# A change to a kernel

A Trainium2 kernel in Tile. Each change is traced through the code before it is run; then its result is given, and at the end why.

## The inputs

From the reference program:

~~~python
kernel_name = 'mk_flamingo_gated_d1_seqx_r2_4d1db9'
~~~

The reference program's inputs, by name, type and shape:

~~~text
x: float32 [8, 512, 512]
ctx_1024: float32 [8, 512, 512]
g_xattn: float32 [1]
g_ffn: float32 [1]
L0_xattn_Wq: float32 [512, 512]
L0_xattn_bq: float32 [512]
L0_xattn_Wk: float32 [512, 512]
L0_xattn_bk: float32 [512]
L0_xattn_Wv: float32 [512, 512]
L0_xattn_bv: float32 [512]
L0_xattn_Wo: float32 [512, 512]
L0_xattn_bo: float32 [512]
L0_ffn_Wr: float32 [512, 8]
L0_ffn_br: float32 [8]
L0_ffn_W1: float32 [8, 512, 2048]
L0_ffn_b1: float32 [8, 2048]
L0_ffn_W2: float32 [8, 2048, 512]
L0_ffn_b2: float32 [8, 512]
~~~

## The kernel

This version passes the check below. Lines that stand in the diff are not repeated here, as marked.

~~~python
from contextlib import ExitStack
# ... lines 2 to 10 stand in the diff
AX = mybir.AxisListType
PSUM = bass.MemoryType.PSUM
DRAM = bass.MemoryType.DRAM
P = 128
B, S, D = 8, 512, 512
NH, HD = 16, 32
QH = P // HD
DC = D // P
TT = S // P
NT = B * TT
# ... lines 21 to 33 stand in the diff
    const = ctx.enter_context(tc.tile_pool(name="const", bufs=1))
    keep = ctx.enter_context(tc.tile_pool(name="keep", bufs=1))
    dram = ctx.enter_context(tc.tile_pool(name="dram", bufs=1, space=DRAM))
    ident = const.tile([P, P], F32, name="ident")
    make_identity(nc, ident)
    nhalf = const.tile([P, 1], F32, name="nhalf")
    nc.gpsimd.memset(nhalf, -0.5)
    def rows_of(ap, n, name):
# ... lines 42 to 51 stand in the diff
    nc.scalar.activation(tg_f, tg_f, AF.Tanh)
    br_c = const.tile([E, 1], F32, name="br_c")
# ... lines 54 to 59 stand in the diff
        probs = at.enter_context(tc.tile_pool(name="probs", bufs=2))
        small = at.enter_context(tc.tile_pool(name="small", bufs=4))
        ps_s = at.enter_context(tc.tile_pool(name="ps_s", bufs=2, space=PSUM))
        ps_t = at.enter_context(tc.tile_pool(name="ps_t", bufs=2, space=PSUM))
        ps_p = at.enter_context(tc.tile_pool(name="ps_p", bufs=1, space=PSUM))
        ps_o = at.enter_context(tc.tile_pool(name="ps_o", bufs=1, space=PSUM))
        x_in, ctx_t, xn_t, q_t, k_t, v_s, o_t = {}, {}, {}, {}, {}, {}, {}
        w = {}
        def load_w(n):
            w[n] = wts.tile([P, DC, D], F32, name=f"w{n}")
            nc.sync.dma_start(out=w[n], in_=a[f"W{n}_t"].rearrange("(c p) o -> p c o", p=P))
        def load_ctx(b):
# ... lines 72 to 78 stand in the diff
            t = wts.tile([P, DC], F32, name=f"b{n}")
            nc.sync.dma_start(out=t, in_=a[f"b{n}_t"])
            return t
        stat = {}
        def norm_stats(key, src):
            mv = small.tile([P, 2], F32, name="mv")
            st = small.tile([P, 6], F32, name="bnst")
            nc.vector.bn_stats(st, src)
            nc.vector.bn_aggr(mv, st)
            rstd = small.tile([P, 1], F32, name="rstd")
            nc.vector.tensor_scalar(rstd, mv[:, 1:2], EPS, None, ALU.add)
            nc.gpsimd.tensor_tensor(rstd, rstd, nhalf, ALU.pow)
            stat[key] = (src, mv, rstd)
        def norm_apply(key):
            src, mv, rstd = stat.pop(key)
            xn = probs.tile([P, D], F32, tag="xn", name="xn", bufs=3)
            nc.vector.tensor_scalar(xn, src, mv[:, 0:1], rstd, ALU.subtract, ALU.mult)
            return xn
        def turned(src):
            pt = ps_t.tile([P, DC, P], F32, tag="pt", name="pt")
            for c in range(DC):
                nc.tensor.transpose(pt[:, c, :], src[:, c * P : (c + 1) * P], ident)
            return pt
        rows_n = {}
        def ln1_stats(b, j):
            norm_stats((1, b, j), x_in.pop((1, b, j)))
        def ln1_apply(b, j):
            rows_n[1, b, j] = norm_apply((1, b, j))
        def ln1_turn(b, j):
            if j == 0:
                xn_t[b] = acts.tile([P, DC, S], F32, tag="xn_t", name=f"xn_t{b}")
            pt = turned(rows_n.pop((1, b, j)))
            nc.scalar.copy(xn_t[b][:, :, j * P : (j + 1) * P], pt)
        def ln2_stats(b, j):
            norm_stats((2, b, j), x_in[2, b, j])
# ... lines 114 to 121 stand in the diff
            pt = turned(rows_n.pop((2, b, j)))
            nc.scalar.copy(xt, pt)
            rows_n[3, b, j] = xt
        def route(b, j):
            t = b * TT + j
            xt = rows_n.pop((3, b, j))
            pl = ps_t.tile([P, P], F32, tag="pt", name="pl")
            for c in range(DC):
                nc.tensor.matmul(pl[:E, :], lhsT=wr[:, c, :], rhs=xt[:, c, :], start=(c == 0), stop=(c == DC - 1))
            lt = small.tile([E, P], F32, name="lt")
            nc.scalar.activation(lt, pl[:E, :], AF.Identity, bias=br_c)
            rows_n[4, b, j] = lt
# ... lines 134 to 142 stand in the diff
        def cols(i):
            return slice(i * P, (i + 1) * P)
        def proj_q(b, c):
            ps = group(lambda ic: w["q"][:, ic, cols(c)], lambda ic: xn_t[b][:, ic, :])
            q_t[b, c] = acts.tile([P, S], F32, tag="q_t", name="q_t")
            nc.scalar.activation(q_t[b, c], ps, AF.Identity, bias=bq[:, c : c + 1], scale=SCALE)
        def proj_k(b, c):
            ps = group(lambda ic: w["k"][:, ic, cols(c)], lambda ic: ctx_t[b][:, ic, :])
            k_t[b, c] = acts.tile([P, S], F32, tag="k_t", name="k_t")
            nc.scalar.activation(k_t[b, c], ps, AF.Identity, bias=bk[:, c : c + 1])
        def proj_v(b, j):
            if j == 0:
# ... lines 155 to 164 stand in the diff
            b, c, qc = u
            if qc == 0:
                sums[b, c] = small.tile([P, TT, QH], F32, name="sums", bufs=2)
            ps = [ps_s.tile([P, 2, S], F32, tag="s", name="s") for _ in range(2)]
            for i in range(QH):
                r = slice(i * HD, (i + 1) * HD)
                nc.tensor.matmul(
                    ps[i // 2][:, i % 2, :],
                    lhsT=q_t[b, c][r, cols(qc)],
                    rhs=k_t[b, c][r, :],
                    start=True,
                    stop=True,
                )
            nm = small.tile([P, QH], F32, name="nm")
            for i in range(2):
                nc.vector.tensor_reduce(nm[:, 2 * i : 2 * i + 2], ps[i], AX.X, ALU.max, negate=True)
            return ps, nm
        def soften(u, ps, nm):
            b, c, qc = u
            pr = probs.tile([P, QH, S], F32, tag="pr", name="pr")
            for i in range(QH):
                nc.scalar.activation(
                    pr[:, i, :],
                    ps[i // 2][:, i % 2, :],
                    AF.Exp,
                    bias=nm[:, i : i + 1],
                    accum_out=sums[b, c][:, qc, i : i + 1],
                )
            p_sb[u] = pr
        def turn_heads(u, heads, evict):
            b, c, qc = u
            if qc == 0 and heads[0] == 0:
                p_t[b, c] = [
                    probs.tile([P, TT, S], F32, tag=f"p_t{i}", name=f"p_t{i}", bufs=1) for i in range(QH)
                ]
            for i in heads:
                pt = turned(p_sb[u][:, i, :])
                evict(p_t[b, c][i][:, :, cols(qc)], pt)
        def weighted(b, c):
            if c == 0:
                o_t[b] = acts.tile([P, DC, S], F32, tag="o_t", name=f"o_t{b}")
            rc = small.tile([P, TT, QH], F32, name="rc", bufs=2)
            nc.vector.reciprocal(rc, sums.pop((b, c)))
            wide = small.tile([P, TT, QH, HD], F32, name="wide", bufs=1)
            nc.gpsimd.tensor_copy(wide, rc.unsqueeze(3).to_broadcast([P, TT, QH, HD]))
            po = ps_o.tile([P, S], F32, tag="po", name="po")
            pts = p_t.pop((b, c))
            for kc in range(TT):
                for i in range(QH):
                    h = QH * c + i
                    nc.tensor.matmul(
                        po[i * HD : (i + 1) * HD, :],
                        lhsT=v_s[b][:, kc, h * HD : (h + 1) * HD],
                        rhs=pts[i][:, kc, :],
                        start=(kc == 0),
                        stop=(kc == TT - 1),
                    )
            pt = ps_t.tile([P, TT, P], F32, tag="pt", name="pt_r")
            for qc in range(TT):
                nc.tensor.transpose(pt[:, qc, :], wide[:, qc, :, :].rearrange("p h d -> p (h d)"), ident)
            over = probs.tile([P, S], F32, tag="over", name="over", bufs=1)
            nc.scalar.copy(over, pt.rearrange("p c q -> p (c q)"))
            nc.vector.tensor_tensor(o_t[b][:, c, :], po, over, ALU.mult)
        def on_act(dst, src):
# ... lines 229 to 257 stand in the diff
            if qc == 0:
                if b + 1 < B and c == 0:
                    for j in range(2, TT):
                        load_x(b + 1, j, 1)
# ... lines 262 to 269 stand in the diff
            load_w("q")
            load_ctx(0)
            load_w("k")
            bq = load_bias("q")
            nc.vector.tensor_scalar(bq, bq, SCALE, None, ALU.mult)
            bk = load_bias("k")
            load_w("v")
            bv_b = wts.tile([P, D], F32, name="bv_b")
            nc.sync.dma_start(out=bv_b, in_=a["bv"].partition_broadcast(P))
            load_w("o")
            bo_b = wts.tile([P, D], F32, name="bo_b")
            nc.sync.dma_start(out=bo_b, in_=a["bo"].partition_broadcast(P))
            nc.vector.tensor_scalar(bo_b, bo_b, tg_x, None, ALU.mult)
            for j in range(TT):
                ln1_stats(0, j)
                ln1_apply(0, j)
                ln1_turn(0, j)
            load_ctx(1)
            for j in range(2):
                load_x(1, j, 1)
            proj_q(0, 0)
            proj_k(0, 0)
            units = [(b, c, qc) for b in range(B) for c in range(DC) for qc in range(TT)]
            soften(units[0], *scores(units[0]))
            for j in range(TT):
                proj_v(0, j)
# ... lines 296 to 302 stand in the diff
                if qc:
# ... lines 304 to 495 stand in the diff
                in_=xn_rows[:, :],
                in_offset=bass.IndirectOffsetOnAxis(ap=slots[:m, e, s : s + 1], axis=0),
# ... lines 498 to 526 stand in the diff
    for e in range(E):
        b2 = ex.tile([P, D], F32, tag="b2", name="b2")
        nc.sync.dma_start(out=b2, in_=a["b2"][e].partition_broadcast(P))
        acc = [ps_a.tile([P, D], F32, tag=f"acc{s}", name=f"acc{s}") for s in range(NST)]
        w1 = w2 = None
        pending = None
        def down(hc, h, w2):
            for s, m in enumerate(ROWS):
                nc.tensor.matmul(
                    acc[s][:m, :],
                    lhsT=h[:, s * P : s * P + m],
                    rhs=w2[:, hc % HG, :],
                    start=(hc == 0),
                    stop=(hc == HC - 1),
                )
        for hc in range(HC):
            if hc % HG == 0:
                g0 = hc * P
                w1 = wp.tile([P, DC, HG * P], F32, tag="w1", name="w1")
                nc.sync.dma_start(
                    out=w1, in_=a["W1"][e, :, g0 : g0 + HG * P].rearrange("(c p) h -> p c h", p=P)
                )
                w2 = wp.tile([P, HG, D], F32, tag="w2", name="w2")
# ... lines 550 to 559 stand in the diff
                        lhsT=w1[:, c, (hc % HG) * P : (hc % HG + 1) * P],
                        rhs=xg_t[e][:, c, cols],
                        start=(c == 0),
                        stop=(c == DC - 1),
                    )
                nc.scalar.activation(h[:, cols], ph, AF.Silu, bias=b1[:, e * HC + hc : e * HC + hc + 1])
            if pending is not None:
                down(*pending)
            pending = (hc, h, w2)
            if hc == HC // 2 and e + 1 < E:
                turn(e + 1)
                if e + 2 < E:
                    gather(e + 2)
        down(*pending)
# ... lines 574 to 595 stand in the diff
    from concourse.bass_utils import run_bass_kernel_spmd as run
    g = {k.removeprefix("L0_xattn_").removeprefix("L0_ffn_"): np.asarray(v) for k, v in inputs.items()}
    arrays = {
        "x": g["x"],
        "ctx_t": g["ctx_1024"].transpose(0, 2, 1),
        "g_xattn": g["g_xattn"],
        "g_ffn": g["g_ffn"],
        **{f"W{n}_t": g[f"W{n}"].T for n in "qkvo"},
        "bq_t": g["bq"].reshape(DC, P).T,
        "bk_t": g["bk"].reshape(DC, P).T,
        "bv": g["bv"],
        "bo": g["bo"],
        "Wr": g["Wr"],
        "br": g["br"],
        "W1": g["W1"],
        "b1_t": g["b1"].reshape(E * HC, P).T,
        "W2": g["W2"],
        "b2": g["b2"],
    }
    arrays = {f"in_{k}": np.ascontiguousarray(v) for k, v in arrays.items()}
    nc = bacc.Bacc("TRN2", target_bir_lowering=False, num_devices=1)
    aps = {
# ... lines 618 to 625 stand in the diff
~~~

## The check

Each version is built for the chip and then run in the instruction-level simulator with its race detector on. The run must end, and the outputs must be finite and agree with the reference within bounds. A version can fail by a data race, a semaphore race, a deadlock, NaN or inf, wrong values, a read of memory that it has not written, or a refusal by the build. The simulator fills memory that was never written with NaN and refuses most reads of bytes that still belong to an earlier tile. Tile gives a tile its slot at its first write; tiles of one tag take their slots in the order in which the code first writes them, while other ready work may be reordered; a deadlock over slots is found when the kernel is built.

## Change 1, to the kernel above

~~~diff
--- before.py
+++ after.py
@@ -2,9 +2,10 @@
 import concourse.bass as bass
 import concourse.tile as tile
 from concourse import mybir
-from concourse.masks import make_identity, make_upper_triangular
+from concourse.masks import make_identity
 from concourse._compat import with_exitstack
 F32 = mybir.dt.float32
+BF16 = mybir.dt.bfloat16
 I32 = mybir.dt.int32
 AF = mybir.ActivationFunctionType
 ALU = mybir.AluOpType
@@ -21,13 +22,14 @@
 E, HID = 8, 2048
 HC = HID // P
 CAP = 615
-CAPP = 624
-HALF = CAPP // 2
-ROWS = [P, P, P, P, CAPP - 4 * P]
+HALVES = [slice(0, 308), slice(308, CAP)]
+ROWS = [P, P, P, P, CAP - 4 * P]
 NST = len(ROWS)
 EPS = 1e-5
 SCALE = 1.0 / float(HD) ** 0.5
 TOP_BIT = 29
+TG = NT // 2
+NONE = 1024
 @with_exitstack
 def gated_block(ctx: ExitStack, tc: tile.TileContext, a: dict, out: bass.AP):
     nc = tc.nc
@@ -42,10 +44,10 @@
         t = const.tile([P, n], F32, name=name)
         nc.sync.dma_start(out=t, in_=ap.partition_broadcast(P))
         return t
-    logits = keep.tile([P, E, NT], F32, name="logits")
-    xn_rows = dram.tile([B * S, D], F32, name="xn_rows")
-    x1_rows = dram.tile([B * S, D], F32, name="x1_rows")
-    eo_rows = dram.tile([E * CAPP, D], F32, name="eo_rows")
+    logits = keep.tile([P, NT, E], F32, name="logits")
+    probs_e = keep.tile([P, NT, E], F32, name="probs_e")
+    gate = keep.tile([P, NT, E], F32, name="gate")
+    xn_rows = dram.tile([B * S + P, D + E], F32, name="xn_rows")
     tg_x = rows_of(a["g_xattn"], 1, "tg_x")
     nc.scalar.activation(tg_x, tg_x, AF.Tanh)
     tg_f = rows_of(a["g_ffn"], 1, "tg_f")
@@ -54,6 +56,78 @@
     nc.sync.dma_start(out=br_c, in_=a["br"].rearrange("(e o) -> e o", o=1))
     wr = const.tile([P, DC, E], F32, name="wr")
     nc.sync.dma_start(out=wr, in_=a["Wr"].rearrange("(c p) e -> p c e", p=P))
+    def iota(name, shape, pattern, base=0, per_row=0, dt=F32):
+        t = const.tile(shape, dt, name=name)
+        nc.gpsimd.iota(
+            t, pattern, base=base, channel_multiplier=per_row, allow_small_or_imprecise_dtypes=True
+        )
+        return t
+    e_m8 = iota("e_m8", [P, E], [[1, E]], base=-E)
+    e_m16 = iota("e_m16", [P, E], [[1, E]], base=-2 * E)
+    lane = iota("lane", [P, P], [[1, P]])
+    row_no = iota("row_no", [P, 1], [[0, 1]], per_row=1)
+    tile_no = iota("tile_no", [P, NST], [[1, NST]])
+    tok_tile = iota("tok_tile", [P, 2, TG], [[1, 2], [2, TG]])
+    spare = iota("spare", [P, 1], [[0, 1]], base=B * S, per_row=1)
+    spare_m = iota("spare_m", [P, 1], [[0, 1]], base=-B * S, per_row=-1)
+    at_r = iota("at_r", [P, P], [[0, P]], per_row=1, dt=I32)
+    at_c = iota("at_c", [P, P], [[1, P]], dt=I32)
+    same = const.tile([P, P], BF16, name="same")
+    before = const.tile([P, P], BF16, name="before")
+    nc.vector.tensor_tensor(before, at_r, at_c, ALU.is_lt)
+    for t in (at_r, at_c):
+        nc.vector.tensor_scalar(t, t, 4, None, ALU.logical_shift_right)
+    nc.vector.tensor_tensor(same, at_r, at_c, ALU.is_equal)
+    nc.vector.tensor_tensor(before, before, same, ALU.mult)
+    ones = const.tile([P, 2 * P], F32, name="ones")
+    nc.gpsimd.memset(ones, 1.0)
+    none = const.tile([P, D + E], F32, name="none")
+    nc.gpsimd.memset(none, 0.0)
+    nc.sync.dma_start(out=xn_rows[B * S :, :], in_=none)
+    nc.sync.dma_start(out=out[B * S :, :], in_=none[:, :D])
+    def choose_soft(pool, t0, t1):
+        n = t1 - t0
+        mx = pool.tile([P, n], F32, tag="mx", name="mx")
+        nc.vector.tensor_reduce(mx, logits[:, t0:t1, :], AX.X, ALU.max)
+        pr = probs_e[:, t0:t1, :]
+        nc.vector.tensor_tensor(
+            pr, logits[:, t0:t1, :], mx.unsqueeze(2).to_broadcast([P, n, E]), ALU.subtract
+        )
+        nc.scalar.activation(pr, pr, AF.Exp)
+    def choose(pool, t0, t1):
+        n = t1 - t0
+        shape = [P, n, E]
+        pr = probs_e[:, t0:t1, :]
+        sm = pool.tile([P, n], F32, tag="sm", name="sm")
+        nc.vector.tensor_reduce(sm, pr, AX.X, ALU.add)
+        nc.vector.reciprocal(sm, sm)
+        nc.vector.tensor_tensor(pr, pr, sm.unsqueeze(2).to_broadcast(shape), ALU.mult)
+        def largest(p, k):
+            m = pool.tile([P, n], F32, tag="m", name="m")
+            nc.vector.tensor_reduce(m, p, AX.X, ALU.max)
+            oh = pool.tile(shape, F32, tag=f"oh{k}", name=f"oh{k}")
+            nc.vector.tensor_tensor(oh, p, m.unsqueeze(2).to_broadcast(shape), ALU.is_equal)
+            nc.vector.scalar_tensor_tensor(
+                oh, oh, -float(E), e_m8.unsqueeze(1).to_broadcast(shape), ALU.mult, ALU.add
+            )
+            nc.vector.tensor_reduce(m, oh, AX.X, ALU.min)
+            nc.vector.tensor_tensor(
+                oh, e_m16.unsqueeze(1).to_broadcast(shape), m.unsqueeze(2).to_broadcast(shape), ALU.is_equal
+            )
+            return oh
+        oh0 = largest(pr, 0)
+        rest = pool.tile(shape, F32, tag="rest", name="rest")
+        nc.vector.scalar_tensor_tensor(rest, oh0, -2.0, pr, ALU.mult, ALU.add)
+        oh1 = largest(rest, 1)
+        g = gate[:, t0:t1, :]
+        nc.vector.tensor_tensor(oh0, oh0, oh1, ALU.add)
+        nc.vector.tensor_tensor(g, pr, oh0, ALU.mult)
+        nc.vector.scalar_tensor_tensor(g, oh0, -1.0, g, ALU.add, ALU.add)
+        weight = pool.tile(shape, F32, tag="weight", name="weight")
+        nc.gpsimd.tensor_scalar(weight, pr, tg_f, None, ALU.mult)
+        nc.sync.dma_start(
+            out=xn_rows[t0 * P : t1 * P, D:].rearrange("(j p) e -> p j e", p=P), in_=weight
+        )
     with ExitStack() as at:
         wts = at.enter_context(tc.tile_pool(name="wts", bufs=1))
         acts = at.enter_context(tc.tile_pool(name="acts", bufs=2))
@@ -72,7 +146,7 @@
             ctx_t[b] = acts.tile([P, DC, S], F32, tag="ctx_t", name=f"ctx_t{b}")
             nc.sync.dma_start(out=ctx_t[b], in_=a["ctx_t"][b].rearrange("(c p) s -> p c s", p=P))
         def load_x(b, j, use):
-            t = acts.tile([P, D], F32, tag=f"x_{use}", name=f"x_{use}", bufs=4)
+            t = acts.tile([P, D], F32, tag=f"x_{use}", name=f"x_{use}", bufs=2 + 2 * use)
             nc.sync.dma_start(out=t, in_=a["x"][b, j * P : (j + 1) * P, :])
             x_in[use, b, j] = t
         def load_bias(n):
@@ -114,8 +188,8 @@
         def ln2_apply(b, j):
             t = b * TT + j
             xn = norm_apply((2, b, j))
-            nc.sync.dma_start(out=x1_rows[t * P : (t + 1) * P, :], in_=x_in.pop((2, b, j)))
-            nc.sync.dma_start(out=xn_rows[t * P : (t + 1) * P, :], in_=xn)
+            nc.sync.dma_start(out=out[t * P : (t + 1) * P, :], in_=x_in.pop((2, b, j)))
+            nc.sync.dma_start(out=xn_rows[t * P : (t + 1) * P, :D], in_=xn)
             rows_n[2, b, j] = xn
         def ln2_turn(b, j):
             xt = probs.tile([P, DC, P], F32, tag="xn2_t", name="xn2_t")
@@ -134,9 +208,10 @@
         def route_turn(b, j):
             pl = ps_t.tile([P, E], F32, tag="pt", name="pl_t")
             nc.tensor.transpose(pl, rows_n.pop((4, b, j)), ident[:E, :E])
-            nc.vector.tensor_copy(logits[:, :, b * TT + j], pl)
-        def group(lhs, rhs):
-            ps = ps_p.tile([P, S], F32, tag="pj", name="pj")
+            nc.vector.tensor_copy(logits[:, b * TT + j, :], pl)
+        def group(lhs, rhs, ps=None):
+            if ps is None:
+                ps = ps_p.tile([P, S], F32, tag="pj", name="pj")
             for ic in range(DC):
                 nc.tensor.matmul(ps, lhsT=lhs(ic), rhs=rhs(ic), start=(ic == 0), stop=(ic == DC - 1))
             return ps
@@ -155,10 +230,12 @@
                 v_s[b] = acts.tile([P, TT, D], F32, tag="v_s", name=f"v_s{b}")
             ps = group(lambda ic: ctx_t[b][:, ic, cols(j)], lambda ic: w["v"][:, ic, :])
             nc.vector.tensor_tensor(v_s[b][:, j, :], ps, bv_b, ALU.add)
-        def proj_o(b, j):
+        def add_bo(b, j):
             x = x_in[2, b, j]
             nc.gpsimd.tensor_tensor(x, x, bo_b, ALU.add)
-            ps = group(lambda ic: o_t[b][:, ic, cols(j)], lambda ic: w["o"][:, ic, :])
+        def proj_o(b, j, ps=None):
+            x = x_in[2, b, j]
+            ps = group(lambda ic: o_t[b][:, ic, cols(j)], lambda ic: w["o"][:, ic, :], ps)
             nc.vector.scalar_tensor_tensor(x, ps, tg_x, x, ALU.mult, ALU.add)
         p_sb, p_t, sums, recips = {}, {}, {}, {}
         def scores(u):
@@ -229,29 +306,32 @@
             nc.scalar.copy(dst, src)
         def on_dve(dst, src):
             nc.vector.tensor_copy(dst, src)
-        def tasks(b, c, qc):
-            nb, nc_ = (b, c + 1) if c + 1 < DC else (b + 1, 0)
-            main, more = [], []
-            if qc == 0 and nb < B:
-                main.append((proj_q, nb, nc_))
-            if qc == 1 and nb < B:
-                main.append((proj_k, nb, nc_))
-            if qc == 2 and b + 1 < B:
-                main.append((proj_v, b + 1, c))
-            if qc == 3 and b > 0:
-                main.append((proj_o, b - 1, c))
+        NQ = B * DC
+        main, more = {}, {}
+        def put(table, q, qc, f, *args):
+            table.setdefault((q + qc // TT, qc % TT), []).append((f, *args))
+        def put_ln2(q, qc, b, j):
+            put(more, q - 1, qc, add_bo, b, j)
+            put(main, q, qc, proj_o, b, j)
+            for i, f in enumerate((ln2_stats, ln2_apply, ln2_turn, route, route_turn)):
+                put(more, q, qc + 1 + i, f, b, j)
+            if j == TT - 1:
+                put(more, q, qc + 7, choose_soft, small, b * TT, (b + 1) * TT)
+                put(more, q, qc + 9, choose, small, b * TT, (b + 1) * TT)
+        for q in range(NQ):
+            b, c = divmod(q, DC)
+            if q + 1 < NQ:
+                put(main, q, 0, proj_q, *divmod(q + 1, DC))
+                put(main, q, 1, proj_k, *divmod(q + 1, DC))
             if b + 1 < B:
-                for j in {0: (0,), 1: (1,), 2: (2, 3), 3: ()}[c]:
-                    step = (ln1_stats, ln1_apply, ln1_turn)
-                    if qc < 3:
-                        more.append((step[qc], b + 1, j))
-            pb, pc = (b, c - 1) if c else (b - 1, DC - 1)
-            if pb > 0:
-                more.append(((ln2_stats, ln2_apply, ln2_turn, route)[qc], pb - 1, pc))
-            ppb, ppc = (pb, pc - 1) if pc else (pb - 1, DC - 1)
-            if ppb > 0 and qc == 0:
-                more.append((route_turn, ppb - 1, ppc))
-            return main, more
+                put(main, q, 2, proj_v, b + 1, c)
+                for j in ((0,), (1,), (2, 3), ())[c]:
+                    for i, f in enumerate((ln1_stats, ln1_apply, ln1_turn)):
+                        put(more, q, i, f, b + 1, j)
+                if b:
+                    put_ln2(q, 3, b - 1, c)
+        for j in range(TT):
+            put_ln2(NQ - DC + j // 2, 2 + j % 2, B - 2, j)
         def loads(b, c, qc):
             if qc == 2 and c == 2 and b + 2 < B:
                 load_ctx(b + 2)
@@ -262,8 +342,15 @@
                 if b + 2 < B and c == 3:
                     for j in range(2):
                         load_x(b + 2, j, 1)
-                if b > 0:
-                    load_x(b - 1, c, 2)
+                if c == DC - 1:
+                    load_x(b, 0, 2)
+                    if b == B - 2:
+                        load_x(b, 1, 2)
+                elif b == B - 1 and c == 0:
+                    load_x(b - 1, 2, 2)
+                    load_x(b - 1, 3, 2)
+                elif 0 < b < B - 1:
+                    load_x(b - 1, c + 1, 2)
         with tc.manual_schedule():
             for j in range(TT):
                 load_x(0, j, 1)
@@ -296,7 +383,6 @@
             for n, u in enumerate(units):
                 b, c, qc = u
                 loads(b, c, qc)
-                main, more = tasks(b, c, qc)
                 nxt = units[n + 1] if n + 1 < len(units) else None
                 if nxt:
                     ps, nm = scores(nxt)
@@ -304,192 +390,155 @@
                     turn_heads(u, (0, 1), on_act)
                 if nxt:
                     soften(nxt, ps, nm)
-                for f, *args in main:
+                for f, *args in main.pop((n // TT, qc), ()):
                     f(*args)
                 if qc == 0:
                     if n:
                         weighted(*units[n - 1][:2])
                     turn_heads(u, (0, 1), on_act)
-                for f, *args in more:
+                for f, *args in more.pop((n // TT, qc), ()):
                     f(*args)
                 turn_heads(u, (2, 3), on_dve)
                 p_sb.pop(u)
-            weighted(B - 1, DC - 1)
-            ln2_stats(B - 2, DC - 1)
-            ln2_apply(B - 2, DC - 1)
-            ln2_turn(B - 2, DC - 1)
-            route_turn(B - 2, DC - 2)
-            route(B - 2, DC - 1)
+            last = B - 1
+            for j in range(1, TT):
+                load_x(last, j, 2)
             for j in range(TT):
-                load_x(B - 1, j, 2)
-            for j in range(TT + 2):
+                add_bo(last, j)
+            weighted(last, DC - 1)
+            for key in sorted(more):
+                for f, *args in more.pop(key):
+                    f(*args)
+            ps = [ps_s.tile([P, 2, S], F32, tag="s", name="s_o") for _ in range(2)]
+            for j in range(TT + 4):
                 if j < TT:
-                    proj_o(B - 1, j)
-                    ln2_stats(B - 1, j)
-                if 1 <= j <= TT:
-                    ln2_apply(B - 1, j - 1)
-                    ln2_turn(B - 1, j - 1)
-                if j == 1:
-                    route_turn(B - 2, DC - 1)
-                if j > 1:
-                    route(B - 1, j - 2)
-            for j in range(TT):
-                route_turn(B - 1, j)
+                    proj_o(last, j, ps[j // 2][:, j % 2, :])
+                    ln2_stats(last, j)
+                    if j:
+                        ln2_apply(last, j - 1)
+                        ln2_turn(last, j - 1)
+                elif j == TT:
+                    ln2_apply(last, TT - 1)
+                    ln2_turn(last, TT - 1)
+                if 2 <= j < TT + 2:
+                    route(last, j - 2)
+                if 3 <= j < TT + 3:
+                    route_turn(last, j - 3)
+            choose_soft(small, NT - TT, NT)
+            choose(small, NT - TT, NT)
     rt = ctx.enter_context(tc.tile_pool(name="rt", bufs=1))
     wp = ctx.enter_context(tc.tile_pool(name="wp", bufs=3))
     hot = ctx.enter_context(tc.tile_pool(name="hot", bufs=2))
     ex = ctx.enter_context(tc.tile_pool(name="ex", bufs=2))
     ps_h = ctx.enter_context(tc.tile_pool(name="ps_h", bufs=3, space=PSUM))
     ps_a = ctx.enter_context(tc.tile_pool(name="ps_a", bufs=1, space=PSUM))
-    full = [P, E, NT]
-    def over_e(t):
-        return t.unsqueeze(1).to_broadcast(full)
-    def over_t(t):
-        return t.unsqueeze(2).to_broadcast(full)
-    def by_token(t):
-        return t.rearrange("p e t -> p t e")
-    def flat(t):
-        return t.rearrange("p e t -> p (e t)")
-    def rtile(name, shape=None, dt=F32):
-        return rt.tile(full if shape is None else shape, dt, name=name)
+    def rtile(name, shape, dt=F32):
+        return rt.tile(shape, dt, name=name)
     tt, stt, ts = nc.vector.tensor_tensor, nc.vector.scalar_tensor_tensor, nc.vector.tensor_scalar
-    ones = rtile("ones", [P, P])
-    nc.gpsimd.memset(ones, 1.0)
-    before = rtile("before", [P, P])
-    make_upper_triangular(nc, before, val=1.0, diag=False)
-    e_m8 = rtile("e_m8")
-    nc.gpsimd.iota(
-        e_m8, [[1, E], [0, NT]], base=-E, channel_multiplier=0, allow_small_or_imprecise_dtypes=True
-    )
-    e_row = rtile("e_row")
-    nc.gpsimd.iota(
-        e_row, [[CAPP, E], [0, NT]], base=0, channel_multiplier=0, allow_small_or_imprecise_dtypes=True
-    )
-    tok = rtile("tok", [P, NT])
-    nc.gpsimd.iota(tok, [[P, NT]], base=0, channel_multiplier=1, allow_small_or_imprecise_dtypes=True)
-    lane = rtile("lane", [P, P])
-    nc.gpsimd.iota(lane, [[1, P]], base=0, channel_multiplier=0, allow_small_or_imprecise_dtypes=True)
-    tile_no = rtile("tile_no", [P, NST])
-    nc.gpsimd.iota(tile_no, [[1, NST]], base=1, channel_multiplier=0, allow_small_or_imprecise_dtypes=True)
-    carry = rtile("carry")
-    nc.gpsimd.memset(carry, 1.0)
-    nc.gpsimd.memset(carry[:, :, 0:1], 0.0)
-    bits = rtile("bits", [P, TOP_BIT + 1], I32)
-    for i in range(TOP_BIT + 1):
-        nc.gpsimd.memset(bits[:, i : i + 1], 1 << i)
     b1 = rtile("b1", [P, E * HC])
     nc.sync.dma_start(out=b1, in_=a["b1_t"])
-    mx = rtile("mx", [P, NT])
-    nc.vector.tensor_reduce(mx, by_token(logits), AX.X, ALU.max)
-    pr = rtile("pr_r")
-    tt(pr, logits, over_e(mx), ALU.subtract)
-    nc.scalar.activation(pr, pr, AF.Exp)
-    sm = rtile("sm", [P, NT])
-    nc.vector.tensor_reduce(sm, by_token(pr), AX.X, ALU.add)
-    nc.vector.reciprocal(sm, sm)
-    tt(pr, pr, over_e(sm), ALU.mult)
-    def largest(p, k):
-        m = rtile(f"m{k}", [P, NT])
-        nc.vector.tensor_reduce(m, by_token(p), AX.X, ALU.max)
-        oh = rtile(f"oh{k}")
-        tt(oh, p, over_e(m), ALU.is_equal)
-        stt(flat(oh), flat(oh), -float(E), flat(e_m8), ALU.mult, ALU.add)
-        first = rtile(f"first{k}", [P, NT])
-        nc.vector.tensor_reduce(first, by_token(oh), AX.X, ALU.min)
-        ts(first, first, float(E), None, ALU.add)
-        tt(oh, e_m8, over_e(first), ALU.is_equal)
-        return m, oh
-    m0, oh0 = largest(pr, 0)
-    rest = rtile("rest")
-    stt(flat(rest), flat(oh0), -2.0, flat(pr), ALU.mult, ALU.add)
-    m1, oh1 = largest(rest, 1)
-    gate = rtile("gate")
-    chosen = rtile("chosen")
-    tt(chosen, oh0, oh1, ALU.add)
-    tt(gate, pr, chosen, ALU.mult)
-    stt(flat(gate), flat(chosen), -1.0, flat(gate), ALU.add, ALU.add)
-    hits = rtile("hits")
-    def total(mask, name):
-        part = rt.tile([P, E], F32, tag="part", name="part")
-        nc.vector.tensor_reduce(part, mask, AX.X, ALU.add)
-        ps = ps_h.tile([P, E], F32, tag="ph", name=name)
-        nc.tensor.matmul(ps, lhsT=ones, rhs=part, start=True, stop=True)
-        return ps
-    thr = rtile("thr", [P, E], I32)
+    by_exp = rtile("by_exp", [P, 2 * P])
+    ps_g = ps_h.tile([P, 2, P], F32, tag="ph", name="ps_g")
+    for i in range(2):
+        g = rtile(f"gate{i}", [P, E, TG])
+        nc.vector.tensor_copy(g, gate.rearrange("p (u i) e -> p i e u", i=2)[:, i])
+        nc.tensor.transpose(ps_g[:, i, :], g.rearrange("p e u -> p (e u)"), ident)
+    nc.vector.tensor_copy(by_exp, ps_g.rearrange("p i l -> p (i l)"))
+    mask = rtile("mask", [P, 2 * P], BF16)
+    thr = rtile("thr", [P, 1], I32)
     nc.vector.memset(thr, 0)
-    cand = rtile("cand", [P, E], I32)
-    inc = rtile("inc", [P, E], I32)
+    cand = rtile("cand", [P, 1], I32)
+    nc.vector.memset(cand, 1 << TOP_BIT)
+    inc = rtile("inc", [P, 1], I32)
     for i in range(TOP_BIT, -1, -1):
-        tt(cand, thr, bits[:, i : i + 1].to_broadcast([P, E]), ALU.bitwise_or)
-        tt(hits, gate, over_t(cand.bitcast(F32)), ALU.is_ge)
-        cnt = total(hits, "cnt")
-        ts(inc, cnt, float(CAP), float(1 << i), ALU.is_ge, ALU.mult)
+        cnt = hot.tile([P, 1], BF16, tag="cnt", name="cnt")
+        with nc.allow_low_precision(reason="whole numbers up to 256"):
+            ts(mask, by_exp, cand.bitcast(F32), None, ALU.is_ge, ALU.add, accum_out=cnt)
+        ps = ps_h.tile([P, 1], F32, tag="ph", name="cnt_ps")
+        nc.tensor.matmul(ps, lhsT=same, rhs=cnt, start=True, stop=True)
+        ts(inc, ps, float(CAP), float(1 << i), ALU.is_ge, ALU.mult)
+        if i:
+            stt(cand, inc, 1 << (i - 1), thr, ALU.bitwise_or, ALU.bitwise_or)
         tt(thr, thr, inc, ALU.bitwise_or)
-    def places(mask, dst):
-        ps = ps_h.tile([P, 2, E * NT], F32, tag="ph", name="places")
-        nc.tensor.matmul(ps[:, 0, :], lhsT=before, rhs=flat(mask), start=True, stop=True)
-        nc.tensor.matmul(ps[:, 1, :], lhsT=ones, rhs=flat(mask), start=True, stop=True)
-        tot = rt.tile([P, E * NT], F32, tag="tot", name="tot")
-        nc.vector.tensor_copy(tot, ps[:, 1, :])
-        run = rt.tile([P, E * NT], F32, tag="run", name="run")
-        nc.vector.tensor_tensor_scan(run, flat(carry), tot, 0.0, ALU.mult, ALU.add)
-        tt(run, run, tot, ALU.subtract)
-        tt(flat(dst), ps[:, 0, :], run, ALU.add)
-    sel = rtile("sel")
-    ties = rtile("ties")
-    pos = rtile("pos")
-    need = rtile("need", [P, E])
-    tt(sel, gate, over_t(thr.bitcast(F32)), ALU.is_gt)
-    tt(ties, gate, over_t(thr.bitcast(F32)), ALU.is_equal)
-    above = total(sel, "above")
-    ts(need, above, -1.0, float(CAP), ALU.mult, ALU.add)
-    places(ties, pos)
-    tt(hits, pos, over_t(need), ALU.is_lt)
-    tt(ties, ties, hits, ALU.mult)
-    tt(sel, sel, ties, ALU.add)
-    places(sel, pos)
-    pos_i = rtile("pos_i", dt=I32)
-    nc.vector.tensor_copy(pos_i, pos)
-    lo_i = rtile("lo_i", dt=I32)
-    ts(lo_i, pos_i, P - 1, None, ALU.bitwise_and)
-    ts(pos_i, pos_i, 7, None, ALU.logical_shift_right)
-    lo = rtile("lo")
-    nc.vector.tensor_copy(lo, lo_i)
-    hi = rtile("hi")
-    nc.vector.tensor_copy(hi, pos_i)
-    stt(flat(hi), flat(hi), 1.0, flat(sel), ALU.add, ALU.mult)
+    above, ties = rtile("above", [P, 2 * P]), rtile("ties", [P, 2 * P])
+    tot = rtile("tot", [P, 2], BF16)
+    with nc.allow_low_precision(reason="whole numbers up to 256"):
+        ts(above, by_exp, thr.bitcast(F32), None, ALU.is_gt, ALU.add, accum_out=tot[:, 0:1])
+        ts(ties, by_exp, thr.bitcast(F32), None, ALU.is_equal, ALU.add, accum_out=tot[:, 1:2])
+    ps = ps_h.tile([P, 2], F32, tag="ph", name="off_ps")
+    nc.tensor.matmul(ps, lhsT=before, rhs=tot, start=True, stop=True)
+    ps_n = ps_h.tile([P, 1], F32, tag="ph", name="n_ps")
+    nc.tensor.matmul(ps_n, lhsT=same, rhs=tot[:, 0:1], start=True, stop=True)
+    run_a, run_t = rtile("run_a", [P, 2 * P]), rtile("run_t", [P, 2 * P])
+    nc.vector.tensor_tensor_scan(run_a, ones, above, 0.0, ALU.mult, ALU.add)
+    nc.vector.tensor_tensor_scan(run_t, ones, ties, 0.0, ALU.mult, ALU.add)
+    off = rtile("off", [P, 2])
+    ts(off, ps, -1.0 - NONE, None, ALU.add)
+    tt(off[:, 1:2], off[:, 1:2], ps_n, ALU.add)
+    stt(run_a, run_a, off[:, 0:1], above, ALU.add, ALU.mult)
+    ts(run_t, run_t, off[:, 1:2], None, ALU.add)
+    stt(ties, run_t, float(CAP - NONE), ties, ALU.is_lt, ALU.mult)
+    tt(run_t, run_t, ties, ALU.mult)
+    stt(run_a, run_a, float(NONE), run_t, ALU.add, ALU.add)
+    ps_b = ps_h.tile([P, 2, P], F32, tag="ph", name="ps_b")
+    for i in range(2):
+        nc.tensor.transpose(ps_b[:, i, :], run_a[:, i * P : (i + 1) * P], ident)
+    pos = rtile("pos", [P, 2, E, TG], I32)
+    flat_p = pos.rearrange("p i e u -> p (i e u)")
+    nc.vector.tensor_copy(flat_p, ps_b.rearrange("p i l -> p (i l)"))
+    lo, hi = rtile("lo", [P, 2, E, TG], I32), rtile("hi", [P, 2, E, TG], I32)
+    ts(lo.rearrange("p i e u -> p (i e u)"), flat_p, P - 1, None, ALU.bitwise_and)
+    ts(hi.rearrange("p i e u -> p (i e u)"), flat_p, 7, None, ALU.logical_shift_right)
     slots = rtile("slots", [P, E, NST], I32)
     def slot_tokens(e):
-        by_tile = hot.tile([P, NT, NST], F32, tag="by_tile", name="by_tile")
-        tt(
-            by_tile,
-            hi[:, e, :].unsqueeze(2).to_broadcast([P, NT, NST]),
-            tile_no.unsqueeze(1).to_broadcast([P, NT, NST]),
-            ALU.is_equal,
+        bt = hot.tile([P, 3, 2, TG, NST], BF16, tag="by_tile", name="by_tile")
+        shape = [P, TG, NST]
+        for i in range(2):
+            tt(
+                bt[:, 0, i],
+                hi[:, i, e, :].unsqueeze(2).to_broadcast(shape),
+                tile_no.unsqueeze(1).to_broadcast(shape),
+                ALU.is_equal,
+            )
+            tt(bt[:, 1, i], bt[:, 0, i], tok_tile[:, i, :].unsqueeze(2).to_broadcast(shape), ALU.mult)
+        ts(
+            bt[:, 2].rearrange("p i u s -> p (i u s)"),
+            bt[:, 0].rearrange("p i u s -> p (i u s)"),
+            row_no,
+            None,
+            ALU.mult,
         )
-        tt(by_tile, by_tile, tok.unsqueeze(2).to_broadcast([P, NT, NST]), ALU.mult)
-        ps = ps_h.tile([P, NST], F32, tag="ph", name="slot_ps")
-        step = NT // 4
+        ps = ps_h.tile([P, 3, NST], F32, tag="ph", name="slot_ps")
+        step = TG // 2
         for g in range(4):
-            by_lane = hot.tile([P, step, P], F32, tag="by_lane", name="by_lane")
+            i, u0 = g // 2, g % 2 * step
+            by_lane = hot.tile([P, step, P], BF16, tag="by_lane", name="by_lane")
             tt(
                 by_lane,
-                lo[:, e, g * step : (g + 1) * step].unsqueeze(2).to_broadcast([P, step, P]),
+                lo[:, i, e, u0 : u0 + step].unsqueeze(2).to_broadcast([P, step, P]),
                 lane.unsqueeze(1).to_broadcast([P, step, P]),
                 ALU.is_equal,
             )
             for j in range(step):
-                t = g * step + j
                 nc.tensor.matmul(
-                    ps, lhsT=by_lane[:, j, :], rhs=by_tile[:, t, :], start=(t == 0), stop=(t == NT - 1)
+                    ps,
+                    lhsT=by_lane[:, j, :],
+                    rhs=bt[:, :, i, u0 + j, :],
+                    start=(g == 0 and j == 0),
+                    stop=(g == 3 and j == step - 1),
                 )
-        nc.vector.tensor_copy(slots[:, e, :], ps)
-    xg, xg_t = {}, {}
+        at = hot.tile([P, 3, NST], F32, tag="at", name="at")
+        nc.vector.tensor_copy(at, ps)
+        tok = hot.tile([P, NST], F32, tag="tok", name="tok")
+        stt(tok, at[:, 1, :], float(P), at[:, 2, :], ALU.mult, ALU.add)
+        stt(tok, at[:, 0, :], spare_m, tok, ALU.mult, ALU.add)
+        ts(slots[:, e, :], tok, spare, None, ALU.add)
+    xg, xg_t, gates = {}, {}, {}
     def gather(e):
         slot_tokens(e)
         xg[e] = []
         for s, m in enumerate(ROWS):
-            t = ex.tile([P, D], F32, tag="xg", name="xg", bufs=NST)
+            t = ex.tile([P, D + E], F32, tag="xg", name="xg", bufs=NST)
             nc.gpsimd.indirect_dma_start(
                 out=t[:m, :],
                 out_offset=None,
@@ -498,29 +547,15 @@
             )
             xg[e].append(t)
     def turn(e):
-        xg_t[e] = ex.tile([P, DC, CAPP], F32, tag="xg_t", name="xg_t")
+        xg_t[e] = ex.tile([P, DC, CAP], F32, tag="xg_t", name="xg_t")
+        gates[e] = ex.tile([P, NST], F32, tag="gates", name="gates")
         for s, (t, m) in enumerate(zip(xg.pop(e), ROWS)):
             pt = ps_h.tile([P, DC, P], F32, tag="ph", name="pt_x")
             for c in range(DC):
                 nc.tensor.transpose(pt[:, c, :m], t[:m, c * P : (c + 1) * P], ident[:m, :m])
             nc.vector.tensor_copy(xg_t[e][:, :, s * P : s * P + m], pt[:, :, :m])
+            nc.gpsimd.tensor_copy(gates[e][:m, s : s + 1], t[:m, D + e : D + e + 1])
     gather(0)
-    pick = rtile("pick")
-    rows, gs = [], []
-    ts(pick, pos, float(CAP - 1), None, ALU.min)
-    tt(pick, pick, e_row, ALU.add)
-    for k, (oh, m) in enumerate(((oh0, m0), (oh1, m1))):
-        tt(hits, oh, pick, ALU.mult)
-        r = rtile(f"row{k}", [P, NT], I32)
-        with nc.allow_low_precision(reason="whole numbers"):
-            nc.vector.tensor_reduce(r, by_token(hits), AX.X, ALU.add)
-        tt(hits, oh, sel, ALU.mult)
-        g = rtile(f"gs{k}", [P, NT])
-        nc.vector.tensor_reduce(g, by_token(hits), AX.X, ALU.add)
-        tt(g, g, m, ALU.mult)
-        ts(g, g, tg_f, None, ALU.mult)
-        rows.append(r)
-        gs.append(g)
     turn(0)
     gather(1)
     HG = 4
@@ -550,10 +585,9 @@
                 nc.sync.dma_start(
                     out=w2, in_=a["W2"][e, g0 : g0 + HG * P, :].rearrange("(c p) d -> p c d", p=P)
                 )
-            h = ex.tile([P, CAPP], F32, tag="h", name="h", bufs=3)
-            for half in range(2):
-                cols = slice(half * HALF, (half + 1) * HALF)
-                ph = ps_h.tile([P, HALF], F32, tag="ph", name="ph")
+            h = ex.tile([P, CAP], F32, tag="h", name="h", bufs=3)
+            for cols in HALVES:
+                ph = ps_h.tile([P, cols.stop - cols.start], F32, tag="ph", name="ph")
                 for c in range(DC):
                     nc.tensor.matmul(
                         ph,
@@ -574,22 +608,14 @@
         for s, m in enumerate(ROWS):
             eo = ex.tile([P, D], F32, tag="eo", name="eo", bufs=4)
             tt(eo[:m, :], acc[s][:m, :], b2[:m, :], ALU.add)
-            r0 = e * CAPP + s * P
-            nc.sync.dma_start(out=eo_rows[r0 : r0 + m, :], in_=eo[:m, :])
-    out_r = out.rearrange("b (j p) d -> (b j) p d", p=P)
-    for t in range(NT):
-        acc_x = ex.tile([P, D], F32, tag="x1", name="x1", bufs=4)
-        nc.sync.dma_start(out=acc_x, in_=x1_rows[t * P : (t + 1) * P, :])
-        for k in range(2):
-            y = ex.tile([P, D], F32, tag="xg", name="y", bufs=NST)
+            nc.scalar.activation(eo[:m, :], eo[:m, :], AF.Copy, scale=gates[e][:m, s : s + 1])
             nc.gpsimd.indirect_dma_start(
-                out=y,
-                out_offset=None,
-                in_=eo_rows[:, :],
-                in_offset=bass.IndirectOffsetOnAxis(ap=rows[k][:, t : t + 1], axis=0),
+                out=out[:, :],
+                out_offset=bass.IndirectOffsetOnAxis(ap=slots[:m, e, s : s + 1], axis=0),
+                in_=eo[:m, :],
+                in_offset=None,
+                compute_op=ALU.add,
             )
-            stt(acc_x, y, gs[k][:, t : t + 1], acc_x, ALU.mult, ALU.add)
-        nc.sync.dma_start(out=out_r[t], in_=acc_x)
 def kernel(**inputs):
     import numpy as np
     import concourse.bacc as bacc
@@ -618,8 +644,8 @@
         k.removeprefix("in_"): nc.dram_tensor(k, v.shape, mybir.dt.from_np(v.dtype), kind="ExternalInput").ap()
         for k, v in arrays.items()
     }
-    out = nc.dram_tensor("out_x", (B, S, D), F32, kind="ExternalOutput").ap()
+    out = nc.dram_tensor("out_x", (B * S + P, D), F32, kind="ExternalOutput").ap()
     with tile.TileContext(nc) as tc:
         gated_block(tc, aps, out)
     r = run(nc, [arrays], core_ids=[0])
-    return r.results[0]["out_x"]
+    return r.results[0]["out_x"][: B * S].reshape(B, S, D)
~~~

### Trace

1. The diff, in order.
   - Constants: `CAPP` goes. `ROWS` becomes 128×4+103 and `HALVES` 308/307. `TG` = 16, `NONE` = 1024.
   - `logits` is relaid as [P, NT, E]. `probs_e` and `gate` are new. `xn_rows` becomes [4224, 520]. `x1_rows` and `eo_rows` go.
   - Const iotas, `same`, `before`, `ones`, `none`, and zero writes to the spare rows are added.
   - `choose_soft` and `choose` run per batch.
   - Tag `x_2` goes from 4 to 6 slots. `ln2_apply` writes to `out`. `add_bo` is split from `proj_o`.
   - `tasks` becomes the tables `main` and `more`. The loads and the tail change.
   - Routing is redone with (expert, u) on partitions. `gather` and `turn` carry a gate column.
   - The output is a scatter-add into `out`, now (4224, 512).

2. Iotas and masks. `before` = at_r < at_c, so p < q, and after both are shifted right by 4 it is multiplied by `same`. As lhsT, `before` gives row q the sum over p < q in the same 16-row group. The bf16 entries are 0 and 1. `same` is written before `before` uses it. Both shifts follow the comparison, and the in-place shifts are int32.

3. Does `choose` pick the right experts? `oh * -8 + (e - 8)` is e-16 where equal and e-8 elsewhere. The minimum is first-16, matched against `e_m16`, which gives one one-hot. `rest` lowers the winner by 2. `g` = pr where chosen, -1 elsewhere. `weight` = pr·tanh(g_ffn), which equals the old `m*tg_f`. GpSimd touches only SBUF here. The slices are [P,4,8], so three dimensions suffice.

4. Task schedule. For b = 1..6, q = 4b+c: `add_bo(b-1,c)` at (q-1,3), `proj_o` at (q,3), stats (q+1,0), apply (q+1,1), turn (q+1,2), route (q+1,3), route_turn (q+2,0).
   - First trip, q=4: x(0,0) is loaded at q=3, qc=0 (`c == DC - 1`) and `add_bo` is at (3,3). `weighted(0,3)` runs at q=4, qc=0, before `proj_o(0,0)` at (4,3).
   - Middle trip, q=14 (b=3, c=2): x(2,2) is loaded at q=13 and used at (13,3).
   - Batch 6: x(6,0), x(6,1) at q=27 and x(6,2), x(6,3) at q=28. `add_bo` is at (27,2), (27,3), (28,2), (28,3), and `proj_o` at (28,2) to (29,3), after `weighted(6,3)` at q=28, qc=0.
   - Batch 6, j=3: route_turn is at (31,0), choose_soft at (31,2), choose at (32,0). The last key lies beyond the loop, and `for key in sorted(more)` runs it.
   - Batch 7: `load_x(7,0)` at q=31 and j=1..3 in the tail.

5. Can slots deadlock? `x_2` at (28,0) holds x(5,3) and four of batch 6, five of six. x(5,3) leaves at (28,1), and batch 7 needs four after batch 6 is gone. `xn` peaks at (q,1) with c=2: one ln2 and two ln1 tiles, all turned at (q,2), so three slots suffice. The stats tiles reach three of four. `xn2_t` in the tail: turn(2) at j=3 comes after route(0) at j=2, so two are live. `o_t[b-1]` ends at q=4b+3, and the third owner starts at q=4b+5. No cycle appears.

6. Tail PSUM. `ps_s` holds two tiles of two banks, the other pools 2+1+1, in total 8. `proj_o(last,j)` uses `ps[j // 2][:, j % 2, :]`, a whole bank of 512 fp32 each, so VectorE reading j=0 and TensorE writing j=1 are in different banks. Later `ps_h` 3 + `ps_a` 5 = 8.

7. SBUF in attention, in bytes, small tiles taken as 32. wts 32768+4096+64 = 36928. acts 16384×4 + 4096×2 + 8192 + 12288 = 94208. probs 6144+4096+16384+32768+2048 = 61440. small 4992+256+2048 = 7296. const about 6240, keep 3072. The sum is 209184. The Trainium skill's SBUF page gives about 208 KiB usable, 212992, so about 3.7 KiB is left. It fits. The diff context shows `wr` and the pool openings.

8. Threshold search. Partition 16e+u, column i·128+p holds token (2u+i)·128+p, so columns and then partitions are in token order. `cnt` is at most 256, exact in bf16, and the matmul sums in fp32 PSUM. Trip i=29: `cand` = 2^29, `inc` is 0 or 2^29; `cand` = inc|2^28|thr uses the old `thr`, and then `thr` takes `inc`. Last trip i=0 skips `cand`. Is an integer immediate legal in bitwise `stt`? The Trainium skill's scalar-operand page says an immediate in bit-vector mode is a raw 32-bit pattern; how the builder encodes it is not printed. The old `ts` with `bitwise_and` passes an int likewise, but through another instruction. That leaves a small open risk.

9. Positions. `off` = count before - 1 - 1024. An above-threshold token gets pos-1024, others 0. Ties add `ps_n`, the expert's total above, and survive only where run_t < 615-1024. Adding 1024 gives pos 0..614 for selected tokens and 1024 for others. 1024 gives hi=8, outside `tile_no` 0..4, so nothing matches. Position 614 gives hi=4, lo=102, inside 103 rows. Each of the new `tt`/`ts`/`stt` calls takes at most one PSUM input.

10. Slot tokens. `tok_tile` = i+2u at most 31 and `row_no` at most 127, exact in bf16. `bt[:, :, i, u0+j, :]` is [P,3,5], matching `ps`. The group starts at g=0,j=0 and stops at g=3,j=7, 32 matmuls in one bank with no other group open there. A filled slot: 128·tile+row-(4096+p)+(4096+p) = token. An empty one gives 4096+p, zeroed by `none`. Indices within one scatter are therefore distinct, as the DMA page demands.

11. Gather and gates. Rows 0..511 come from `xn`, 512..519 from `weight` for every batch including the tail `choose`, and spares from `none`. `turn` reads only `t[:m]`. `gates` has two slots: gates[e] is read at the end of e, gates[e+1] is written mid e, gates[e+2] mid e+1. The second ends after the first frees it. ScalarE Copy with a [m,1] pointer scale is a form of scale ScalarE takes.

12. Do accumulates into `out` race? The sync queue writes x1 rows, then GpSimd queues 40 scatter-adds, and experts share tokens. The DMA page says queue order is no completion order and each accumulate must wait for the last. The calls name `out=out[:, :]`, overlapping every previous write. No semaphore is hand-written; Tile generates waits from recorded accesses, so the overlapping WAW would be serialized if an ExternalOutput AP is tracked like a pool tile. The printed lines do not contradict that. `eo` reuse is a tile dependency.

13. Outcome. Schedule, slots, space and index algebra all close. The riskiest new access is the scatter-add `out=out[:, :]` with `compute_op=ALU.add`, ordered by Tile's dependency on the overlapping whole-tensor view. The bitwise `stt` immediate is second. Neither gives a demonstrated fault, so the forecast is that it passes.

Verdict before the run: it passes the check (chance of passing: 77 in 100).

### Result

The version passed the check. It also gave the right result on a Trainium2 chip.

## Why change 1 passed

A near version deadlocked:

~~~text
DeadlockException: Deadlock detected!
Tile x_2_7551 (needed by I-7552, InstDMACopy from kernel.py::150) is waiting for a slot of tag 'x_2' (without tag= or offset=, a tile's tag is its name) of pool 'acts' (bufs=4); all of that tag's slots are held by x_2_7004, x_2_7303, x_2_7305, x_2_7549.
If the tiles on a line above must be live at the same time, raise bufs= for their tag or give some of them another tag.
  line 648, in kernel: with tile.TileContext(nc) as tc:
~~~

From that version to this one:

~~~diff
--- before.py
+++ after.py
@@ -147,5 +147,5 @@
             nc.sync.dma_start(out=ctx_t[b], in_=a["ctx_t"][b].rearrange("(c p) s -> p c s", p=P))
         def load_x(b, j, use):
-            t = acts.tile([P, D], F32, tag=f"x_{use}", name=f"x_{use}", bufs=4)
+            t = acts.tile([P, D], F32, tag=f"x_{use}", name=f"x_{use}", bufs=2 + 2 * use)
             nc.sync.dma_start(out=t, in_=a["x"][b, j * P : (j + 1) * P, :])
             x_in[use, b, j] = t
~~~

Tag `x_2`, the one that the near version ran out of, holds the most live tiles at unit (28,0). x(5,3) came in at q=26 and leaves only at (28,1), where `ln2_apply` stores it. x(6,0) and x(6,1) came in at q=27, because of `if b == B - 2`. At (28,0) the branch `elif b == B - 1 and c == 0` loads x(6,2) and x(6,3). That makes five live tiles, and `bufs=2 + 2 * use` gives six slots for use 2.

With `bufs=4` the build stopped. `x_2_7551` wanted a slot held by `x_2_7004`, `x_2_7303`, `x_2_7305`, `x_2_7549`. The message does not name the tiles. By load order they are likely x(6,3) waiting on x(5,3), x(6,0), x(6,1) and x(6,2).

Under `tc.manual_schedule()` the load comes in code order before the stats and store that would free x(5,3), so the wait closes on itself. The rule comes from the code and the message: live tiles of a tag at a first write must not exceed its slots when the access that would free one comes later in the fixed order of the engine that makes that write. That build gave no program, so nothing reached a chip.

The kernel before the change kept four slots because it loaded one `x_2` row tile per qc=0 in the loop and batch 7's four only after it.

The trace in hindsight. The forecast was right. Step 5 decided it: five of six `x_2` slots at (28,0), freed at (28,1), which is the overflow that four slots cannot hold. One phrase is false. Step 11 says "Rows 0..511 come from `xn`, 512..519 from `weight`"; these are columns of `xn_rows`, whose rows are tokens 0..4095 plus 128 spares.

Step 7's printed terms recount to 209184 bytes, about 3,600 below about 212,800. Steps 8 and 12 left doubts on the builder: the integer immediate in the bitwise `stt`, and dependency tracking on `out`. The pass settles the first for the build and this run. For the scatter-adds, the race detector and the right result on the chip found no fault here.

To carry over. When a manually scheduled change moves loads earlier or issues them in pairs, count the live tiles of that tag at each load, including the irregular last batches, against `bufs`, and note whether the freeing read comes later in code order.
